# A change to a kernel

A Trainium2 kernel in raw Bass. Each change is traced through the code before it is run; then its result is given, and at the end why.

## The inputs

From the reference program:

~~~python
kernel_name = 'mk_gnn_resnorm_d1_gnn_r32_f2fc92'
~~~

The reference program's inputs, by name, type and shape:

~~~text
x: float32 [3125, 160]
src: int32 [103125]
dst: int32 [103125]
edge_attr_4: float32 [103125, 4]
edge_attr_64: float32 [103125, 64]
node_vec1: float32 [3125, 1]
L0_gnn_lin1_ws: float32 [64, 64]
L0_gnn_lin1_wv: float32 [32, 32]
L0_gnn_fc_w1: float32 [64, 64]
L0_gnn_fc_w2: float32 [64, 224]
L0_gnn_sc_ws: float32 [64, 96]
L0_gnn_sc_wv: float32 [32, 32]
L0_gnn_lin2_ws: float32 [96, 96]
L0_gnn_lin2_wv: float32 [128, 32]
~~~

## The kernel

This version passes the check below. Parts that the changes do not touch are left out, as marked.

~~~python
import math
import numpy as np
import concourse.bass as bass
from concourse import mybir
from concourse.alu_op_type import AluOpType as ALU
F32 = mybir.dt.float32
I32 = mybir.dt.int32
ACT = mybir.ActivationFunctionType
AX = mybir.AxisListType
P = 128
S_CH, V_CH = 64, 32
FEAT = S_CH + 3 * V_CH
HID = 64
W_COLS = 2 * S_CH + 3 * V_CH
O_S = 96
O_ALL = O_S + 3 * V_CH
COMP = 4
WINDOW = 32
PROD = 2 * S_CH + 9 * V_CH
TILES = 7
UNIT = TILES * P
STEPS = [(0, 1), (2, 3), (4, 5), (6,)]
GROUPS = [(ab, ts) for ts in STEPS for ab in (0, 1)]
NG = len(GROUPS)
ORDER = [(ab, t) for ab, ts in GROUPS for t in ts]
SLOTS = len(ORDER)
FIRST = [sum(len(ts) for _, ts in GROUPS[:g]) for g in range(NG)]
PAIR_ATTR = SLOTS * COMP
INDEX_COLS = [(FIRST[2 * q], FIRST[2 * q + 1] + len(STEPS[q])) for q in range(len(STEPS))]
HALF = FIRST[4]
HALVES = [(0, 4 * P), (4 * P, UNIT)]
C_PA = 0
C_PB = C_PA + P
C_W1 = C_PB + P
C_W2 = C_W1 + P
C_OUT = C_W2 + W_COLS
OUT_S = V_CH
OUT_V = (P, P + V_CH, 0)
TERMS = [(0, P), (OUT_S, P + V_CH), (OUT_S, P + V_CH), (0, P), (2 * V_CH, P), (2 * V_CH, P), (0, P)]
TERM_AT = [C_OUT + sum(n for _, n in TERMS[:t]) for t in range(len(TERMS))]
W_PACK = C_OUT + sum(n for _, n in TERMS)
CROSS = [(0, 2, -1, 1), (1, 0, -1, 2), (1, 2, 1, 0), (2, 0, 1, 1), (0, 1, 1, 2), (2, 1, -1, 0)]
def build(nc, xa_d, xb_d, x_d, src_d, dst_tiles_d, dst_units_d, attr_d, edges_d, node_d, weights_d, out_d, n_nodes, n_edges):
    node_tiles = math.ceil((n_nodes + 1) / P)
    NN = node_tiles * P
    n_units = dst_units_d.shape[0]
# ... lines 47 to 50 left out
    EMPTY = tuple(j for j, (ab, t) in enumerate(ORDER)
                  if (2 * (pairs - 1) + ab) * UNIT + t * P >= n_edges)
    assert n_nodes <= last_base and 0 < last_rows <= P
    sb = lambda name, shape, dt=F32: nc.alloc_sbuf_tensor(name, shape, dt)
    sem = nc.alloc_semaphore
# ... lines 56 to 62 left out
    index = [sb(f"index{q}", [P, b - a], I32) for q, (a, b) in enumerate(INDEX_COLS)]
    ident = sb("ident", [P, P])
    ones = sb("ones", [P, P])
    iota = sb("iota", [P, WINDOW])
    sums_1 = sb("sums_1", [P, NN])
    sums_v = sb("sums_v", [P, 6 * NN])
    lo = sb("lo", [n_units, 1])
    hi = sb("hi", [n_units, 1])
    span = sb("span", [n_units, 1], I32)
# ... lines 72 to 76 left out
    total = sb("total", [P, 1])
    base_i = sb("base_i", [P, n_units], I32)
    passes_i = sb("passes_i", [P, pairs + 1], I32)
    ARENA = 2 * NN + node_tiles * FEAT
    arena = sb("arena", [P, ARENA])
    xa = arena[:, 0:NN]
    xb = arena[:, NN:2 * NN]
    h_all = arena[:, 2 * NN:].rearrange("p (i c) -> p i c", c=FEAT)
    at = [0]
    def cut(n):
        at[0] += n
        assert at[0] <= ARENA
        return arena[:, at[0] - n:at[0]]
    sums_sb = cut(2 * PROD).rearrange("p (u c) -> p u c", u=2)
    onehot = cut(SLOTS * WINDOW)
    y_at = at[0]
    gathered = cut(SLOTS * FEAT).rearrange("p (j c) -> p j c", c=FEAT)
    products = cut(NG * 2 * PROD).rearrange("p (g t c) -> p g t c", g=NG, t=2)
    y_all = arena[:, y_at:y_at + node_tiles * FEAT].rearrange("p (i c) -> p i c", c=FEAT)
    Y_FIRST = SLOTS
    selector = sb("selector", [P, SLOTS * P])
    hidden = sb("hidden", [P, UNIT])
    small = sb("small", [P, 2 * O_S + 2 * FEAT + 2 * 6])
# ... lines 100 to 105 left out
    banks = [nc.alloc_psum_tensor(f"bank{i}", [P, 512], F32) for i in range(8)]
    w_ps = banks[0:4]
    sums_ps = banks[4:6]
# ... lines 109 to 113 left out
    table = nc.dram_tensor("h_table", [NN, FEAT], F32, kind="Internal").ap()
    X_SPLIT = (0, 4, 10, 17, node_tiles)
    TABLE_SPLIT = (0, 11, 21, node_tiles)
    WEIGHT_SPLIT = (0, C_W1, C_OUT, W_PACK)
    NORM_SPLIT = (0, 9, node_tiles - 8, node_tiles)
    s_weights = [sem(f"{what}_weights_loaded") for what in ("projection", "mlp", "output")]
    s_nodes = sem("node_attr_loaded")
    s_x = [sem(f"x_loaded{i}") for i in range(len(X_SPLIT) - 1)]
# ... lines 122 to 124 left out
    s_ones = sem("ones_made")
    s_const = sem("constants_made")
    s_const_step = sem("constant_steps")
    s_lin1 = sem("lin1_scaled")
    s_out_w = sem("output_weights_scaled")
    s_xb_zero = sem("x_b_rows_zeroed")
    s_h_mm = sem("h_multiplied")
# ... lines 132 to 150 left out
    s_turned = sem("sums_transposed")
    s_added = sem("sums_added")
    s_zeroed = sem("accumulators_zeroed")
    s_xsum = sem("x_placed_in_accumulators")
    s_xr = [sem("first_x_rows_loaded"), sem("last_x_rows_loaded")]
    s_fin = sem("output_multiplied")
    s_gate = sem("gate_ready")
# ... lines 158 to 163 left out
    s_out = sem("output_stored")
    def w_of(rows, col, n):
        return weights[rows[0]:rows[1], col:col + n]
    def passes_of(eng, v):
        return eng.value_load(passes_i[0:1, bass.ds(v, 1)], min_val=1, max_val=max_passes)
    def counted(eng, reg):
        return eng.snap(reg, min_val=0, max_val=pairs * max_passes)
    WARM_UP = 8
    STORE_SPLIT = (0, 9, node_tiles - 8, node_tiles - 4, node_tiles - 1)
    NORM_DVE = node_tiles - 6
    def batch_parts(a, b):
        if b < node_tiles:
            return [(P, a, b)]
        return [(P, a, b - 1), (last_rows, b - 1, b)]
    def normalise(eng, i):
        rows = last_rows if i == node_tiles - 1 else P
        y = y_all[0:rows, i, :]
        return eng.tensor_scalar(y, y, moments[0:rows, 2 * i:2 * i + 1], std[0:rows, i:i + 1],
                                 ALU.subtract, ALU.mult)
    with nc.Block() as block:
        @block.sync
        def _(sp):
            def load_weights(k):
                a, b = WEIGHT_SPLIT[k:k + 2]
                sp.dma_start(weights[:, a:b], weights_d[:, a:b]).then_inc(s_weights[k], 16)
            def load_x(k):
                a, b = (t * P for t in X_SPLIT[k:k + 2])
                sp.dma_start(xa[:, a:b], xa_d[:, a:b]).then_inc(s_x[k], 16)
                sp.dma_start(xb[3 * V_CH:P, a:b], xb_d[:, a:b]).then_inc(s_x[k], 16)
            load_weights(0)
            load_x(0)
            load_x(1)
# ... lines 196 to 203 left out
            with sp.register("sync_iteration") as reg:
                sp.reg_mov(reg, 0)
                with sp.Fori(0, pairs) as v:
                    n = passes_of(sp, v)
                    with sp.Fori(0, n):
# ... lines 209 to 214 left out
                        for q, (a, b) in enumerate(INDEX_COLS):
                            sp.wait_ge(s_prod, it * NG + 2 * (q + 1))
                            sp.dma_start(index[q][:, :],
                                         src_d[bass.ds(v, 1), :, a:b].rearrange("a p n -> (a p) n"))\
# ... lines 219 to 224 left out
                for half, (a, b) in enumerate(HALVES):
                    sp.wait_ge(s_hid_mm, it * 2 + (half + 1))
                    sp.dma_start(edges[:, a:b], edges_d[pairs - 1, :, a:b]).then_inc(s_edges[half], 16)
                sp.dma_start(sums_1[S_CH:P, :], xa_d[0:S_CH, :]).then_inc(s_xsum, 16)
                for i, v_i in enumerate((xa_d[S_CH:S_CH + V_CH, :], xa_d[S_CH + V_CH:P, :], xb_d)):
                    sp.dma_start(sums_v[3 * V_CH:P, 2 * i * NN:(2 * i + 1) * NN], v_i).then_inc(s_xsum, 16)
                sp.wait_ge(s_prod, it * NG + NG)
                sp.dma_start(y_all[:, 0:Y_FIRST, :], x_d[0:Y_FIRST * P, :].rearrange("(i p) c -> p i c", p=P))\
                  .then_inc(s_xr[0], 16)
                sp.wait_ge(s_agg, it * NG + NG)
            full = node_tiles - 1
            sp.dma_start(y_all[:, Y_FIRST:full, :],
                         x_d[Y_FIRST * P:full * P, :].rearrange("(i p) c -> p i c", p=P)).then_inc(s_xr[1], 16)
            sp.dma_start(y_all[0:last_rows, full, :], x_d[full * P:n_nodes, :]).then_inc(s_xr[1], 16)
            for a, b in zip(STORE_SPLIT, STORE_SPLIT[1:]):
# ... lines 240 to 242 left out
                sp.dma_start(out_d[a * P:b * P, :].rearrange("(i p) c -> p i c", p=P), y_all[:, a:b, :])\
                  .then_inc(s_out, 16)
            sp.wait_ge(s_norm_v, node_tiles - NORM_DVE)
            sp.dma_start(out_d[full * P:n_nodes, :], y_all[0:last_rows, full, :]).then_inc(s_out, 16)
            sp.wait_ge(s_out, len(STORE_SPLIT) * 16)
        @block.gpsimd
        def _(pool):
            pool.memset(ones[:, :], 1.0).then_inc(s_ones, 1)
            pool.memset(xb[0:3 * V_CH, :], 0.0).then_inc(s_xb_zero, 1)
            pool.memset(eps[:, :], 1e-5).then_inc(s_const, 1)
            pool.memset(ident[:, :], 0.0).then_inc(s_const_step, 1)
            pool.wait_ge(s_const_step, 1)
            pool.affine_select(out=ident[:, :], in_=ident[:, :], compare_op=ALU.not_equal, fill=1.0, base=0,
                               pattern=[[-1, P]], channel_multiplier=1).then_inc(s_const, 1)
            pool.iota(iota[:, :], pattern=[[1, WINDOW]], base=0, channel_multiplier=0,
                      allow_small_or_imprecise_dtypes=True).then_inc(s_const, 1)
            pool.memset(sums_v[0:3 * V_CH, :], 0.0).then_inc(s_zeroed, 1)
            pool.wait_ge(s_ctl, 1)
            def gather_pair(v, reg, empty):
                n = passes_of(pool, v)
                with pool.Fori(0, n):
                    it = counted(pool, reg)
                    for g, (ab, ts) in enumerate(GROUPS):
                        if g % 2 == 0:
                            pool.wait_ge(s_index[g // 2], it * 16 + 16)
                        pool.wait_ge(s_prod, it * NG + (g + 1))
                        pool.sem_inc(s_slot, 1)
                        for j in range(FIRST[g], FIRST[g] + len(ts)):
                            col = j - INDEX_COLS[g // 2][0]
                            rows = 16 if j in empty else P
                            pool.wait_ge(s_table, 3 * 16)
                            pool.indirect_dma_start(
                                out=gathered[0:rows, j, :], out_offset=None, in_=table,
                                in_offset=bass.IndirectOffsetOnAxis(ap=index[g // 2][0:rows, col:col + 1], axis=0))\
                                .then_inc(s_gather[j], 16)
                    pool.reg_add(reg, reg, 1)
            with pool.register("pool_iteration") as reg:
                pool.reg_mov(reg, 0)
                with pool.Fori(0, pairs - 1) as v:
                    gather_pair(v, reg, ())
                gather_pair(pairs - 1, reg, EMPTY)
            for b in range(len(NORM_SPLIT) - 1):
                pool.wait_ge(s_rstd, b + 1)
                for i in range(NORM_SPLIT[b], min(NORM_SPLIT[b + 1], NORM_DVE)):
                    normalise(nc.gpsimd, i).then_inc(s_norm, 1)
        @block.scalar
        def _(act):
            act.dma_start(node_attr[:, :], node_d).then_inc(s_nodes, 16)
            act.wait_ge(s_nodes, 16)
            for i in range(node_tiles):
                act.wait_ge(s_h_mm, i + 1)
                nc.scalar.activation(h_all[:, i, :], w_ps[i % 4][:, 0:FEAT], ACT.Copy, scale=node_attr[:, i:i + 1])\
                  .then_inc(s_h_sb, 1)
                if i + 1 in TABLE_SPLIT:
                    a = TABLE_SPLIT[TABLE_SPLIT.index(i + 1) - 1]
                    act.wait_ge(s_h_sb, i + 1)
                    act.dma_start(table[a * P:(i + 1) * P, :].rearrange("(i p) c -> p i c", p=P),
                                  h_all[:, a:i + 1, :]).then_inc(s_table, 16)
            def silu(k, half, first):
                a, b = HALVES[half]
                act.wait_ge(s_hid_mm, k * 2 + (half + 3))
                if not first:
                    act.wait_ge(s_w, (k - 1) * NG + 4 * (half + 1))
                nc.scalar.activation(hidden[:, a:b], hidden_ps[:, 0:b - a], ACT.Silu, scale=1 / math.sqrt(HID))\
                  .then_inc(s_hid, 1)
            silu(0, 0, True)
            silu(0, 1, True)
            act.wait_ge(s_ctl, 1)
            n_it = act.value_load(passes_i[0:1, pairs:pairs + 1], min_val=pairs, max_val=pairs * max_passes)
            with act.Fori(0, n_it) as it:
                silu(it + 1, 0, False)
                silu(it + 1, 1, False)
                for u in (0, 1):
                    act.wait_ge(s_agg, it * NG + (2 * NG - 1 + u))
                    act.wait_ge(s_turned, it * 2 + (u + 1))
                    nc.scalar.activation(sums_sb[:, u, :], sums_ps[u][:, 0:PROD], ACT.Copy)\
                      .then_inc(s_copied[u], 1)
            for i in range(node_tiles):
                rows = last_rows if i == node_tiles - 1 else P
                act.wait_ge(s_fin, i + 1)
                if i >= 2:
                    act.wait_ge(s_yv, i - 1)
                nc.scalar.activation(gate_sb[0:rows, i % 2, :], out_ps[i % len(out_ps)][0:rows, OUT_S:OUT_S + O_S],
                                     ACT.Sigmoid, scale=node_attr[0:rows, i:i + 1]).then_inc(s_gate, 1)
                if i + 1 == node_tiles or i in NORM_SPLIT[1:]:
                    b = node_tiles if i + 1 == node_tiles else i
                    a = NORM_SPLIT[NORM_SPLIT.index(b) - 1]
                    act.wait_ge(s_mom, b)
                    variance = moments[:, :].rearrange("p (i m) -> p i m", m=2)[:, :, 1]
                    for r, lo_tile, hi_tile in batch_parts(a, b):
                        last = nc.scalar.activation(std[0:r, lo_tile:hi_tile], variance[0:r, lo_tile:hi_tile],
                                                    ACT.Sqrt, bias=eps[0:r, :])
                    last.then_inc(s_std, 1)
        @block.vector
        def _(dve):
            chain = [0]
            def link(ins):
                chain[0] += 1
                ins.then_inc(s_chain, 1)
                dve.wait_ge(s_chain, chain[0])
            def scale(rows, col, n, by):
                w = w_of(rows, col, n)
                return nc.vector.tensor_scalar(w, w, by, None, ALU.mult)
            dve.sem_inc(s_prod, NG)
            dve.sem_inc(s_added, 2)
            dve.wait_ge(s_weights[0], 16)
            scale((0, S_CH), C_PA, P, 1 / math.sqrt(S_CH))
            scale((S_CH, P), C_PA, P, 1 / math.sqrt(V_CH))
            scale((3 * V_CH, P), C_PB, P, 1 / math.sqrt(V_CH)).then_inc(s_lin1, 1)
            dve.wait_ge(s_dstu, 16)
            nc.vector.tensor_reduce(lo[:, :], dst_units[:, :], AX.X, ALU.min)
            link(nc.vector.tensor_reduce(hi[:, :], dst_units[:, :], AX.X, ALU.max))
# ... lines 355 to 360 left out
            nc.vector.tensor_scalar(diag[:, 0:n_units], eye, lo[:, 0:1], None, ALU.mult)
            nc.vector.tensor_scalar(diag[:, n_units:], eye, passes[:, 0:1], None, ALU.mult).then_inc(s_diag, 1)
            dve.wait_ge(s_rows, 1)
            link(nc.vector.tensor_copy(unit_rows[:, :], turned[:, 0:2 * n_units]))
# ... lines 365 to 383 left out
            dve.wait_ge(s_weights[2], 16)
            c = 1 / math.sqrt(HID) / math.sqrt(16.0)
            width = lambda a, b: sum(n for _, n in TERMS[a:b])
            scale((0, S_CH), TERM_AT[0], width(0, 1), c / math.sqrt(96.0))
            scale((S_CH, P), TERM_AT[0], width(0, 1), 1 / math.sqrt(S_CH))
            scale((0, V_CH), TERM_AT[1], width(1, 4), c / math.sqrt(128.0))
            scale((V_CH, 2 * V_CH), TERM_AT[1], width(1, 4), c / math.sqrt(96.0) / math.sqrt(3.0))
            scale((3 * V_CH, P), TERM_AT[1], width(1, 4), 1 / math.sqrt(V_CH))
            scale((0, 2 * V_CH), TERM_AT[4], width(4, 7), c / math.sqrt(128.0))
            rows = (2 * V_CH, 3 * V_CH)
            c3 = c / math.sqrt(128.0) / math.sqrt(2.0)
            for i in range(3):
                scale(rows, TERM_AT[1 + i], width(1 + i, 2 + i), CROSS[2 * i][2] * c3)
            for k in range(3):
                last = scale(rows, TERM_AT[4 + k], width(4 + k, 5 + k), CROSS[5 - 2 * k][2] * c3)
            last.then_inc(s_out_w, 1)
            nc.vector.memset(sums_1[0:S_CH, :], 0.0).then_inc(s_zeroed, 1)
            dve.wait_ge(s_h_mm, node_tiles)
            nc.vector.memset(sums_sb[:, 0, :], 0.0).then_inc(s_copied[0], 1)
            nc.vector.memset(sums_sb[:, 1, :], 0.0).then_inc(s_copied[1], 1)
            def multiply(it, g):
                ab, ts = GROUPS[g]
                n, j0 = len(ts), FIRST[g]
                w = w_ps[g % 4]
                dve.wait_ge(s_w, it * NG + (g + 1))
                dve.wait_ge(s_agg, it * NG + (g + 1))
                for k in range(n):
                    dve.wait_ge(s_gather[j0 + k], it * 16 + 16)
                wv = w[:, 0:n * W_COLS].rearrange("p (t c) -> p t c", t=n)
                es = gathered[:, j0:j0 + n, 0:S_CH].rearrange("p t (a c) -> p t a c", a=1)\
                    .to_broadcast([P, n, 2, S_CH])
                nc.vector.tensor_tensor(
                    products[:, g, 0:n, 0:2 * S_CH].rearrange("p t (a c) -> p t a c", a=2),
                    wv[:, :, 0:2 * S_CH].rearrange("p t (a c) -> p t a c", a=2), es, ALU.mult)
                for k in range(n):
                    kinds = wv[:, k, 2 * S_CH:].rearrange("p (i a c) -> p i a c", i=1, a=3)\
                        .to_broadcast([P, 3, 3, V_CH])
                    ev = gathered[:, j0 + k, S_CH:].rearrange("p (i a c) -> p i a c", i=3, a=1)\
                        .to_broadcast([P, 3, 3, V_CH])
                    last = nc.vector.tensor_tensor(
                        products[:, g, k, 2 * S_CH:].rearrange("p (i a c) -> p i a c", i=3, a=3),
                        kinds, ev, ALU.mult)
                last.then_inc(s_prod, 1)
            def hot_of(half):
                n = (HALF, SLOTS - HALF)[half]
                return n, onehot[:, half * HALF * WINDOW:(half * HALF + n) * WINDOW].rearrange("p (j n) -> p j n", n=WINDOW)
            def point(it, v, half):
                n, hot = hot_of(half)
                r = rel[:, bass.ds(v * SLOTS + half * HALF, n)].rearrange("p (j n) -> p j n", n=1)\
                    .to_broadcast([P, n, WINDOW])
                io = iota[:, :].rearrange("p (j n) -> p j n", j=1).to_broadcast([P, n, WINDOW])
                dve.wait_ge(s_rel, it + 1)
                nc.vector.tensor_tensor(hot, io, r, ALU.is_equal).then_inc(s_onehot, 1)
            def select(it, v, half):
                n, hot = hot_of(half)
                a = half * HALF
                dve.wait_ge(s_onehot, it * 2 + (half + 1))
                dve.wait_ge(s_attr, v * 16 + 16)
                dve.wait_ge(s_agg, it * NG + 4 * (half + 1))
                e = attr[:, bass.ds((v * SLOTS + a) * COMP, n * COMP)].rearrange("p (j k n) -> p j k n", k=COMP, n=1)\
                    .to_broadcast([P, n, COMP, WINDOW])
                nc.vector.tensor_tensor(
                    selector[:, a * P:(a + n) * P].rearrange("p (j k n) -> p j k n", k=COMP, n=WINDOW),
                    hot.rearrange("p j (k n) -> p j k n", k=1).to_broadcast([P, n, COMP, WINDOW]), e, ALU.mult)\
                    .then_inc(s_sel, 1)
            def add_sums(it, u, base, bank=turned_ps):
                dve.wait_ge(s_turned, it * 2 + (u + 1))
                dve.wait_ge(s_added, it * 2 + (u + 2))
                def add(tensor, r0, src0, rows, set0, set_step, n_sets, off, stride):
                    ps = bass.AP(bank, src0 * 512 + off, [[512, rows], [stride, n_sets], [1, WINDOW]])
                    acc = tensor[r0:r0 + rows, :].rearrange("p (s n) -> p s n", n=NN)\
                        [:, set0:set0 + set_step * (n_sets - 1) + 1:set_step, bass.ds(base, WINDOW)]
                    return nc.vector.tensor_tensor(acc, ps, acc, ALU.add)
                k0 = WINDOW
                add(sums_1, 0, 0, S_CH, 0, 1, 1, 0, P)
                add(sums_v, 0, S_CH, S_CH, 1, 2, 3, k0 + 2 * WINDOW, -WINDOW)
                add(sums_v, 0, 0, V_CH, 0, 2, 3, P, P)
                add(sums_v, V_CH, V_CH, V_CH, 0, 2, 3, P + k0, P + WINDOW)
                add(sums_v, 2 * V_CH, 2 * V_CH, V_CH, 0, 1, 4, P + k0 + 2 * WINDOW, 2 * WINDOW)
                add(sums_v, 2 * V_CH, 2 * V_CH, V_CH, 4, 1, 2, P + k0 + WINDOW, 2 * P).then_inc(s_added, 1)
            dve.wait_ge(s_zeroed, 2)
            with dve.register("vector_iteration") as reg, dve.register("window_a") as window_a, \
                    dve.register("window_b") as window_b:
# ... lines 467 to 471 left out
                def move_window(v, u, j):
                    start = dve.value_load(base_i[0:1, bass.ds(v * 2 + u, 1)], min_val=0, max_val=n_nodes)
                    dve.reg_alu(windows[u], start + j * WINDOW, last_base, ALU.min)
                with dve.Fori(0, pairs) as v:
                    n = passes_of(dve, v)
                    with dve.Fori(0, n) as j:
# ... lines 478 to 492 left out
                        r = rel[:, bass.ds(v * SLOTS, SLOTS)]
                        nc.vector.tensor_scalar(r, r, -float(WINDOW), None, ALU.add).then_inc(s_rel, 1)
                        multiply(it, 6)
                        multiply(it, 7)
# ... lines 497 to 500 left out
            for i in range(node_tiles):
# ... lines 502 to 511 left out
                nc.vector.scalar_tensor_tensor(out=t[:, 0:S_CH], in0=o[0:rows, OUT_S:OUT_S + S_CH], scalar=a,
                                               in1=gate[:, 0:S_CH], op0=ALU.mult, op1=ALU.mult)
                vectors = t[:, S_CH:].rearrange("p (d k) -> p k d", k=3)
                for k, n in ((0, 2), (2, 1)):
                    last = nc.vector.scalar_tensor_tensor(
                        out=vectors[:, k:k + n, :],
                        in0=o[0:rows, OUT_V[k]:OUT_V[k] + n * V_CH].rearrange("p (k d) -> p k d", k=n), scalar=a,
                        in1=gate[:, S_CH:].rearrange("p (k d) -> p k d", k=1).to_broadcast([rows, n, V_CH]),
                        op0=ALU.mult, op1=ALU.mult)
                link(last)
                y = y_all[0:rows, i, :]
                nc.vector.tensor_tensor(y, y, t, ALU.add).then_inc(s_yv, 1)
                dve.wait_ge(s_yv, i + 1)
                link(nc.vector.bn_stats(bn[0:rows, i % 2, :], y))
                nc.vector.bn_aggr(moments[0:rows, 2 * i:2 * i + 2], bn[0:rows, i % 2, :]).then_inc(s_mom, 1)
                if i + 1 == node_tiles or i - 1 in NORM_SPLIT[1:]:
                    b = NORM_SPLIT.index(node_tiles if i + 1 == node_tiles else i - 1)
                    dve.wait_ge(s_std, b)
                    for r, a, z in batch_parts(NORM_SPLIT[b - 1], NORM_SPLIT[b]):
                        last = nc.vector.reciprocal(std[0:r, a:z], std[0:r, a:z])
                    last.then_inc(s_rstd, 1)
                    if NORM_SPLIT[b] > NORM_DVE:
                        dve.wait_ge(s_rstd, b)
# ... lines 535 to 537 left out
        def _(pe):
            pe.sem_inc(s_agg, NG)
            pe.sem_inc(s_hid_mm, 2)
            UNIT_ROWS_AFTER = node_tiles // 2
            pe.wait_ge(s_ones, 1)
            for _ in range(WARM_UP):
                nc.tensor.matmul(turned[:, 0:P], ones[:, :], ones[:, :], start=True, stop=True)
            pe.wait_ge(s_lin1, 1)
            pe.wait_ge(s_xb_zero, 1)
            for i in range(node_tiles):
                n0 = i * P
                if i in X_SPLIT:
                    pe.wait_ge(s_x[X_SPLIT.index(i)], 32)
                if i == UNIT_ROWS_AFTER:
                    pe.wait_ge(s_diag, 1)
                    nc.tensor.matmul(turned[:, 0:2 * n_units], ones[0:n_units, :], diag[:, :], start=True,
                                     stop=True).then_inc(s_rows, 1)
                if i >= 4:
                    pe.wait_ge(s_h_sb, i - 3)
                o = w_ps[i % 4]
                nc.tensor.matmul(o[:, 0:P], xa[:, n0:n0 + P], w_of((0, P), C_PA, P),
                                 start=True, stop=False, skip_group_check=True)
                nc.tensor.matmul(o[:, FEAT - P:FEAT], xb[:, n0:n0 + P], w_of((0, P), C_PB, P),
                                 start=False, stop=True, skip_group_check=True).then_inc(s_h_mm, 1)
            def hidden_half(k, half, first=False):
                a, b = HALVES[half]
                pe.wait_ge(s_edges[half], k * 16 + 16)
                if first:
                    pe.wait_ge(s_weights[1], 16)
                if half or not first:
                    pe.wait_ge(s_hid, k * 2 + half)
                nc.tensor.matmul(hidden_ps[:, 0:b - a], w_of((0, P), C_W1, P), edges[:, a:b], start=True, stop=True)\
                  .then_inc(s_hid_mm, 1)
            def mlp_pair(it, q):
                pe.wait_ge(s_hid, it * 2 + (1 + q // 2))
                pe.wait_ge(s_prod, it * NG + (2 * q + 6))
                for k, t in enumerate(STEPS[q]):
                    for ab in (0, 1):
                        r = slice(ab * HID, (ab + 1) * HID)
                        last = nc.tensor.matmul(w_ps[(2 * q + ab) % 4][:, k * W_COLS:(k + 1) * W_COLS],
                                                hidden[r, t * P:(t + 1) * P],
                                                w_of((r.start, r.stop), C_W2, W_COLS), start=True, stop=True)
                        if k == len(STEPS[q]) - 1:
                            last.then_inc(s_w, 1)
            def sum_group(it, g):
                ab, ts = GROUPS[g]
                if g % 4 == 0:
                    pe.wait_ge(s_sel, it * 2 + (1 + g // 4))
                if g < 2:
                    pe.wait_ge(s_copied[ab], it + 1)
                pe.wait_ge(s_prod, it * NG + (NG + g + 1))
                for k, t in enumerate(ts):
                    j = FIRST[g] + k
                    last = nc.tensor.matmul(sums_ps[ab][:, 0:PROD], selector[:, j * P:(j + 1) * P],
                                            products[:, g, k, :], start=(t == 0), stop=(t == TILES - 1))
                last.then_inc(s_agg, 1)
            def turn(it, u, last_b=False):
                pe.wait_ge(s_copied[u], it + 1)
                if last_b:
                    pe.wait_ge(s_hid, it * 2 + 2)
                else:
                    pe.wait_ge(s_added, it * 2 + (u + 2))
                to = last_turned_ps if last_b else turned_ps
                nc.tensor.transpose(to[:, 0:P], sums_sb[:, u, 0:2 * S_CH], ident[:, :])
                for i in range(3):
                    c0 = 2 * S_CH + i * 3 * V_CH
                    last = nc.tensor.transpose(to[0:3 * V_CH, (i + 1) * P:(i + 2) * P],
                                               sums_sb[:, u, c0:c0 + 3 * V_CH], ident[:, :])
                last.then_inc(s_turned, 1)
            hidden_half(0, 0, True)
            hidden_half(0, 1, True)
            mlp_pair(0, 0)
            pe.wait_ge(s_ctl, 1)
            n_it = pe.value_load(passes_i[0:1, pairs:pairs + 1], min_val=pairs, max_val=pairs * max_passes)
            with pe.Fori(0, n_it) as it:
# ... lines 613 to 629 left out
            turn(n_it, 1, last_b=True)
            pe.wait_ge(s_added, n_it * 2 + 4)
            pe.wait_ge(s_out_w, 1)
            pe.wait_ge(s_xsum, 4 * 16)
            for i in range(node_tiles):
                if i >= len(out_ps):
                    pe.wait_ge(s_yv, i - len(out_ps) + 1)
                o = out_ps[i % len(out_ps)]
                n0 = i * P
                sums = [sums_1[:, n0:n0 + P]]
                for c in range(3):
                    sums.append(sums_v[:, 2 * c * NN + n0:2 * c * NN + n0 + P])
                for k in range(3):
                    m0 = (5 - 2 * k) * NN + n0
                    sums.append(sums_v[0:3 * V_CH, m0:m0 + P])
                for t, (col, width) in enumerate(TERMS):
                    last = nc.tensor.matmul(o[:, col:col + width], sums[t],
                                            w_of((0, sums[t].shape[0]), TERM_AT[t], width), start=(t == 0),
                                            stop=(t == len(TERMS) - 1), skip_group_check=True)
                last.then_inc(s_fin, 1)
def kernel(x, src, dst, edge_attr_4, edge_attr_64, node_vec1, L0_gnn_lin1_ws, L0_gnn_lin1_wv, L0_gnn_fc_w1,
           L0_gnn_fc_w2, L0_gnn_sc_ws, L0_gnn_sc_wv, L0_gnn_lin2_ws, L0_gnn_lin2_wv):
# ... lines 652 to 656 left out
    l1s, l1v, scs, scv = map(arr, (L0_gnn_lin1_ws, L0_gnn_lin1_wv, L0_gnn_sc_ws, L0_gnn_sc_wv))
    l2s, l2v = map(arr, (L0_gnn_lin2_ws, L0_gnn_lin2_wv))
    n, e = x.shape[0], src.shape[0]
    tiles = math.ceil((n + 1) / P)
    NN = tiles * P
    pairs = math.ceil(e / (2 * UNIT))
    e_pad = pairs * 2 * UNIT
    def padded(v, fill=0):
        out = np.full((e_pad,) + v.shape[1:], fill, v.dtype)
        out[:e] = v
        return out
    def by_tile(v):
        v = v.reshape((pairs, 2, TILES, P) + v.shape[1:])
        v = np.stack([v[:, ab, t] for ab, t in ORDER], axis=1)
        return np.ascontiguousarray(np.swapaxes(v, 1, 2))
# ... lines 672 to 678 left out
    vectors = x[:, S_CH:].reshape(n, V_CH, 3).transpose(2, 1, 0)
    xa = np.zeros((P, NN), x.dtype)
    xa[:S_CH, :n] = x[:, :S_CH].T
    xa[S_CH:, :n] = vectors[:2].reshape(2 * V_CH, n)
    xb = np.zeros((V_CH, NN), x.dtype)
# ... lines 684 to 691 left out
    w[:S_CH, C_PA:C_PA + S_CH] = l1s
    w[S_CH:S_CH + V_CH, C_PA + S_CH:C_PA + S_CH + V_CH] = l1v
    w[S_CH + V_CH:, C_PA + S_CH + V_CH:C_PA + P] = l1v
    w[3 * V_CH:, C_PB + P - V_CH:C_PB + P] = l1v
    def place(term, row, col, block):
        c = TERM_AT[term] + col - TERMS[term][0]
        w[row:row + block.shape[0], c:c + block.shape[1]] = block
    place(0, 0, OUT_S, l2s[:S_CH])
    place(0, S_CH, OUT_S, scs)
    for i in range(3):
        place(1 + i, 0, OUT_V[i], l2v[S_CH:S_CH + V_CH])
        place(1 + i, V_CH, OUT_S, l2s[S_CH:])
        place(1 + i, 2 * V_CH, OUT_V[CROSS[2 * i][3]], l2v[S_CH + V_CH:])
        place(1 + i, 3 * V_CH, OUT_V[i], scv)
        place(4 + i, 0, OUT_V[i], l2v[:S_CH])
        place(4 + i, 2 * V_CH, OUT_V[CROSS[5 - 2 * i][3]], l2v[S_CH + V_CH:])
    arrays = {"xa": xa, "xb": xb, "x": x, "src": src_t, "dst_tiles": dst_t,
              "dst_units": dst_p.reshape(pairs * 2, UNIT), "attr": attr_t, "edges": edges, "node": node, "weights": w}
    nc = bacc.Bacc("TRN2", target_bir_lowering=False, num_devices=1)
    args = [nc.dram_tensor(f"{k}_dram", v.shape, mybir.dt.from_np(v.dtype), kind="ExternalInput").ap()
            for k, v in arrays.items()]
    out = nc.dram_tensor("out_dram", x.shape, F32, kind="ExternalOutput").ap()
# ... lines 714 to 717 left out
~~~

## The check

Each version is built for the chip and then run in the instruction-level simulator with its race detector on. The run must end, and the outputs must be finite and agree with the reference within bounds. A version can fail by a data race, a semaphore race, a deadlock, NaN or inf, wrong values, a read of memory that it has not written, or a refusal by the build. The simulator fills memory that was never written with NaN and refuses most reads of bytes that still belong to an earlier tile.

## Change 1, to the kernel above

~~~diff
--- before.py
+++ after.py
@@ -17,6 +17,14 @@
 COMP = 4
 WINDOW = 32
 PROD = 2 * S_CH + 9 * V_CH
+KIND_STEP = 5 * V_CH
+AT_ES = 3 * V_CH
+MOVED = [(0, (0, 1, 5 * V_CH), V_CH),
+         (5 * V_CH, (3 * V_CH, 3, 2 * V_CH), 0),
+         (6 * V_CH, (0, 1, 7 * V_CH), 0),
+         (6 * V_CH, (0, 1, 6 * V_CH), 0)]
+SUMS = 7 * V_CH
+TAIL = 4 * V_CH
 TILES = 7
 UNIT = TILES * P
 STEPS = [(0, 1), (2, 3), (4, 5), (6,)]
@@ -34,12 +42,11 @@
 C_W1 = C_PB + P
 C_W2 = C_W1 + P
 C_OUT = C_W2 + W_COLS
-OUT_S = V_CH
-OUT_V = (P, P + V_CH, 0)
-TERMS = [(0, P), (OUT_S, P + V_CH), (OUT_S, P + V_CH), (0, P), (2 * V_CH, P), (2 * V_CH, P), (0, P)]
+OUT_S = 0
+OUT_V = tuple(O_S + i * V_CH for i in range(3))
+TERMS = [(0, O_S + 2 * V_CH), (O_S, 3 * V_CH), (0, OUT_V[1]), (0, OUT_V[2]), (0, O_ALL), (O_S, 3 * V_CH), (0, O_ALL)]
 TERM_AT = [C_OUT + sum(n for _, n in TERMS[:t]) for t in range(len(TERMS))]
 W_PACK = C_OUT + sum(n for _, n in TERMS)
-CROSS = [(0, 2, -1, 1), (1, 0, -1, 2), (1, 2, 1, 0), (2, 0, 1, 1), (0, 1, 1, 2), (2, 1, -1, 0)]
 def build(nc, xa_d, xb_d, x_d, src_d, dst_tiles_d, dst_units_d, attr_d, edges_d, node_d, weights_d, out_d, n_nodes, n_edges):
     node_tiles = math.ceil((n_nodes + 1) / P)
     NN = node_tiles * P
@@ -64,8 +71,10 @@
     ident = sb("ident", [P, P])
     ones = sb("ones", [P, P])
     iota = sb("iota", [P, WINDOW])
-    sums_1 = sb("sums_1", [P, NN])
-    sums_v = sb("sums_v", [P, 6 * NN])
+    xa = sb("xa", [P, NN])
+    acc_k = sb("acc_k", [P, COMP * NN])
+    acc_c = sb("acc_c", [P, 2 * NN])
+    xb = acc_k[:, 0:NN]
     lo = sb("lo", [n_units, 1])
     hi = sb("hi", [n_units, 1])
     span = sb("span", [n_units, 1], I32)
@@ -77,20 +86,19 @@
     total = sb("total", [P, 1])
     base_i = sb("base_i", [P, n_units], I32)
     passes_i = sb("passes_i", [P, pairs + 1], I32)
-    ARENA = 2 * NN + node_tiles * FEAT
+    ARENA = 2 * SUMS + SLOTS * WINDOW + SLOTS * FEAT + NG * 2 * PROD
     arena = sb("arena", [P, ARENA])
-    xa = arena[:, 0:NN]
-    xb = arena[:, NN:2 * NN]
-    h_all = arena[:, 2 * NN:].rearrange("p (i c) -> p i c", c=FEAT)
+    h_all = arena[:, ARENA - node_tiles * FEAT:].rearrange("p (i c) -> p i c", c=FEAT)
     at = [0]
     def cut(n):
         at[0] += n
         assert at[0] <= ARENA
         return arena[:, at[0] - n:at[0]]
-    sums_sb = cut(2 * PROD).rearrange("p (u c) -> p u c", u=2)
+    sums_sb = cut(2 * SUMS).rearrange("p (u c) -> p u c", u=2)
     onehot = cut(SLOTS * WINDOW)
     y_at = at[0]
     gathered = cut(SLOTS * FEAT).rearrange("p (j c) -> p j c", c=FEAT)
+    products_at = at[0]
     products = cut(NG * 2 * PROD).rearrange("p (g t c) -> p g t c", g=NG, t=2)
     y_all = arena[:, y_at:y_at + node_tiles * FEAT].rearrange("p (i c) -> p i c", c=FEAT)
     Y_FIRST = SLOTS
@@ -151,7 +159,7 @@
     s_turned = sem("sums_transposed")
     s_added = sem("sums_added")
     s_zeroed = sem("accumulators_zeroed")
-    s_xsum = sem("x_placed_in_accumulators")
+    s_sums_zero = sem("unit_sums_zeroed")
     s_xr = [sem("first_x_rows_loaded"), sem("last_x_rows_loaded")]
     s_fin = sem("output_multiplied")
     s_gate = sem("gate_ready")
@@ -189,7 +197,7 @@
             def load_x(k):
                 a, b = (t * P for t in X_SPLIT[k:k + 2])
                 sp.dma_start(xa[:, a:b], xa_d[:, a:b]).then_inc(s_x[k], 16)
-                sp.dma_start(xb[3 * V_CH:P, a:b], xb_d[:, a:b]).then_inc(s_x[k], 16)
+                sp.dma_start(xb[0:V_CH, a:b], xb_d[:, a:b]).then_inc(s_x[k], 16)
             load_weights(0)
             load_x(0)
             load_x(1)
@@ -225,9 +233,6 @@
                 for half, (a, b) in enumerate(HALVES):
                     sp.wait_ge(s_hid_mm, it * 2 + (half + 1))
                     sp.dma_start(edges[:, a:b], edges_d[pairs - 1, :, a:b]).then_inc(s_edges[half], 16)
-                sp.dma_start(sums_1[S_CH:P, :], xa_d[0:S_CH, :]).then_inc(s_xsum, 16)
-                for i, v_i in enumerate((xa_d[S_CH:S_CH + V_CH, :], xa_d[S_CH + V_CH:P, :], xb_d)):
-                    sp.dma_start(sums_v[3 * V_CH:P, 2 * i * NN:(2 * i + 1) * NN], v_i).then_inc(s_xsum, 16)
                 sp.wait_ge(s_prod, it * NG + NG)
                 sp.dma_start(y_all[:, 0:Y_FIRST, :], x_d[0:Y_FIRST * P, :].rearrange("(i p) c -> p i c", p=P))\
                   .then_inc(s_xr[0], 16)
@@ -248,7 +253,7 @@
         @block.gpsimd
         def _(pool):
             pool.memset(ones[:, :], 1.0).then_inc(s_ones, 1)
-            pool.memset(xb[0:3 * V_CH, :], 0.0).then_inc(s_xb_zero, 1)
+            pool.memset(xb[2 * V_CH:P, :], 0.0).then_inc(s_xb_zero, 1)
             pool.memset(eps[:, :], 1e-5).then_inc(s_const, 1)
             pool.memset(ident[:, :], 0.0).then_inc(s_const_step, 1)
             pool.wait_ge(s_const_step, 1)
@@ -256,7 +261,8 @@
                                pattern=[[-1, P]], channel_multiplier=1).then_inc(s_const, 1)
             pool.iota(iota[:, :], pattern=[[1, WINDOW]], base=0, channel_multiplier=0,
                       allow_small_or_imprecise_dtypes=True).then_inc(s_const, 1)
-            pool.memset(sums_v[0:3 * V_CH, :], 0.0).then_inc(s_zeroed, 1)
+            pool.memset(acc_k[:, NN:], 0.0).then_inc(s_zeroed, 1)
+            pool.memset(acc_c[:, :], 0.0).then_inc(s_zeroed, 1)
             pool.wait_ge(s_ctl, 1)
             def gather_pair(v, reg, empty):
                 n = passes_of(pool, v)
@@ -315,7 +321,7 @@
                 for u in (0, 1):
                     act.wait_ge(s_agg, it * NG + (2 * NG - 1 + u))
                     act.wait_ge(s_turned, it * 2 + (u + 1))
-                    nc.scalar.activation(sums_sb[:, u, :], sums_ps[u][:, 0:PROD], ACT.Copy)\
+                    nc.scalar.activation(sums_sb[:, u, :], sums_ps[u][:, 0:SUMS], ACT.Copy)\
                       .then_inc(s_copied[u], 1)
             for i in range(node_tiles):
                 rows = last_rows if i == node_tiles - 1 else P
@@ -345,10 +351,11 @@
                 return nc.vector.tensor_scalar(w, w, by, None, ALU.mult)
             dve.sem_inc(s_prod, NG)
             dve.sem_inc(s_added, 2)
+            nc.vector.memset(xb[V_CH:2 * V_CH, :], 0.0).then_inc(s_xb_zero, 1)
             dve.wait_ge(s_weights[0], 16)
             scale((0, S_CH), C_PA, P, 1 / math.sqrt(S_CH))
             scale((S_CH, P), C_PA, P, 1 / math.sqrt(V_CH))
-            scale((3 * V_CH, P), C_PB, P, 1 / math.sqrt(V_CH)).then_inc(s_lin1, 1)
+            scale((0, V_CH), C_PB, P, 1 / math.sqrt(V_CH)).then_inc(s_lin1, 1)
             dve.wait_ge(s_dstu, 16)
             nc.vector.tensor_reduce(lo[:, :], dst_units[:, :], AX.X, ALU.min)
             link(nc.vector.tensor_reduce(hi[:, :], dst_units[:, :], AX.X, ALU.max))
@@ -384,21 +391,24 @@
             dve.wait_ge(s_weights[2], 16)
             c = 1 / math.sqrt(HID) / math.sqrt(16.0)
             width = lambda a, b: sum(n for _, n in TERMS[a:b])
-            scale((0, S_CH), TERM_AT[0], width(0, 1), c / math.sqrt(96.0))
-            scale((S_CH, P), TERM_AT[0], width(0, 1), 1 / math.sqrt(S_CH))
-            scale((0, V_CH), TERM_AT[1], width(1, 4), c / math.sqrt(128.0))
-            scale((V_CH, 2 * V_CH), TERM_AT[1], width(1, 4), c / math.sqrt(96.0) / math.sqrt(3.0))
-            scale((3 * V_CH, P), TERM_AT[1], width(1, 4), 1 / math.sqrt(V_CH))
-            scale((0, 2 * V_CH), TERM_AT[4], width(4, 7), c / math.sqrt(128.0))
-            rows = (2 * V_CH, 3 * V_CH)
+            low, mid, high = (0, V_CH), (V_CH, 2 * V_CH), (2 * V_CH, P)
+            scale((0, S_CH), TERM_AT[0], width(0, 1), 1 / math.sqrt(S_CH))
+            scale((S_CH, P), TERM_AT[0], width(0, 1), 1 / math.sqrt(V_CH))
+            scale(low, TERM_AT[1], width(1, 2), 1 / math.sqrt(V_CH))
+            scale(mid, TERM_AT[1], width(1, 2), c / math.sqrt(128.0))
+            scale(high, TERM_AT[1], width(1, 5), c / math.sqrt(128.0))
+            scale((0, S_CH), TERM_AT[2], width(2, 5), c / math.sqrt(96.0) / math.sqrt(3.0))
             c3 = c / math.sqrt(128.0) / math.sqrt(2.0)
-            for i in range(3):
-                scale(rows, TERM_AT[1 + i], width(1 + i, 2 + i), CROSS[2 * i][2] * c3)
-            for k in range(3):
-                last = scale(rows, TERM_AT[4 + k], width(4 + k, 5 + k), CROSS[5 - 2 * k][2] * c3)
-            last.then_inc(s_out_w, 1)
-            nc.vector.memset(sums_1[0:S_CH, :], 0.0).then_inc(s_zeroed, 1)
-            dve.wait_ge(s_h_mm, node_tiles)
+            scale(low, TERM_AT[5], width(5, 6), -c3)
+            scale(mid, TERM_AT[5], width(5, 6), c3)
+            scale((2 * V_CH, 3 * V_CH), TERM_AT[5], width(5, 6), -c3)
+            scale((3 * V_CH, P), TERM_AT[5], width(5, 6), c3)
+            scale(low, TERM_AT[6], width(6, 7), c3)
+            scale(mid, TERM_AT[6], width(6, 7), -c3)
+            scale(high, TERM_AT[6], width(6, 7), c / math.sqrt(96.0)).then_inc(s_out_w, 1)
+            nc.vector.memset(sums_ps[0][:, 0:SUMS], 0.0).then_inc(s_sums_zero, 1)
+            nc.vector.memset(sums_ps[1][:, 0:SUMS], 0.0).then_inc(s_sums_zero, 1)
+            dve.wait_ge(s_sums_zero, 2)
             nc.vector.memset(sums_sb[:, 0, :], 0.0).then_inc(s_copied[0], 1)
             nc.vector.memset(sums_sb[:, 1, :], 0.0).then_inc(s_copied[1], 1)
             def multiply(it, g):
@@ -413,16 +423,16 @@
                 es = gathered[:, j0:j0 + n, 0:S_CH].rearrange("p t (a c) -> p t a c", a=1)\
                     .to_broadcast([P, n, 2, S_CH])
                 nc.vector.tensor_tensor(
-                    products[:, g, 0:n, 0:2 * S_CH].rearrange("p t (a c) -> p t a c", a=2),
+                    products[:, g, 0:n, AT_ES:].rearrange("p t (a c) -> p t a c", a=2)[:, :, :, 0:S_CH],
                     wv[:, :, 0:2 * S_CH].rearrange("p t (a c) -> p t a c", a=2), es, ALU.mult)
                 for k in range(n):
-                    kinds = wv[:, k, 2 * S_CH:].rearrange("p (i a c) -> p i a c", i=1, a=3)\
+                    kinds = wv[:, k, 2 * S_CH:].rearrange("p (a i c) -> p a i c", a=3, i=1)\
                         .to_broadcast([P, 3, 3, V_CH])
-                    ev = gathered[:, j0 + k, S_CH:].rearrange("p (i a c) -> p i a c", i=3, a=1)\
+                    ev = gathered[:, j0 + k, S_CH:].rearrange("p (a i c) -> p a i c", a=1, i=3)\
                         .to_broadcast([P, 3, 3, V_CH])
                     last = nc.vector.tensor_tensor(
-                        products[:, g, k, 2 * S_CH:].rearrange("p (i a c) -> p i a c", i=3, a=3),
-                        kinds, ev, ALU.mult)
+                        bass.AP(arena, products_at + (2 * g + k) * PROD,
+                                [[ARENA, P], [KIND_STEP, 3], [V_CH, 3], [1, V_CH]]), kinds, ev, ALU.mult)
                 last.then_inc(s_prod, 1)
             def hot_of(half):
                 n = (HALF, SLOTS - HALF)[half]
@@ -449,18 +459,12 @@
             def add_sums(it, u, base, bank=turned_ps):
                 dve.wait_ge(s_turned, it * 2 + (u + 1))
                 dve.wait_ge(s_added, it * 2 + (u + 2))
-                def add(tensor, r0, src0, rows, set0, set_step, n_sets, off, stride):
-                    ps = bass.AP(bank, src0 * 512 + off, [[512, rows], [stride, n_sets], [1, WINDOW]])
-                    acc = tensor[r0:r0 + rows, :].rearrange("p (s n) -> p s n", n=NN)\
-                        [:, set0:set0 + set_step * (n_sets - 1) + 1:set_step, bass.ds(base, WINDOW)]
+                def add(tensor, sets, col):
+                    ps = bass.AP(bank, col, [[512, P], [WINDOW, sets], [1, WINDOW]])
+                    acc = tensor[:, :].rearrange("p (s n) -> p s n", n=NN)[:, :, bass.ds(base, WINDOW)]
                     return nc.vector.tensor_tensor(acc, ps, acc, ALU.add)
-                k0 = WINDOW
-                add(sums_1, 0, 0, S_CH, 0, 1, 1, 0, P)
-                add(sums_v, 0, S_CH, S_CH, 1, 2, 3, k0 + 2 * WINDOW, -WINDOW)
-                add(sums_v, 0, 0, V_CH, 0, 2, 3, P, P)
-                add(sums_v, V_CH, V_CH, V_CH, 0, 2, 3, P + k0, P + WINDOW)
-                add(sums_v, 2 * V_CH, 2 * V_CH, V_CH, 0, 1, 4, P + k0 + 2 * WINDOW, 2 * WINDOW)
-                add(sums_v, 2 * V_CH, 2 * V_CH, V_CH, 4, 1, 2, P + k0 + WINDOW, 2 * P).then_inc(s_added, 1)
+                add(acc_k, COMP, 0)
+                add(acc_c, 2, TAIL).then_inc(s_added, 1)
             dve.wait_ge(s_zeroed, 2)
             with dve.register("vector_iteration") as reg, dve.register("window_a") as window_a, \
                     dve.register("window_b") as window_b:
@@ -512,12 +516,10 @@
                 nc.vector.scalar_tensor_tensor(out=t[:, 0:S_CH], in0=o[0:rows, OUT_S:OUT_S + S_CH], scalar=a,
                                                in1=gate[:, 0:S_CH], op0=ALU.mult, op1=ALU.mult)
                 vectors = t[:, S_CH:].rearrange("p (d k) -> p k d", k=3)
-                for k, n in ((0, 2), (2, 1)):
-                    last = nc.vector.scalar_tensor_tensor(
-                        out=vectors[:, k:k + n, :],
-                        in0=o[0:rows, OUT_V[k]:OUT_V[k] + n * V_CH].rearrange("p (k d) -> p k d", k=n), scalar=a,
-                        in1=gate[:, S_CH:].rearrange("p (k d) -> p k d", k=1).to_broadcast([rows, n, V_CH]),
-                        op0=ALU.mult, op1=ALU.mult)
+                last = nc.vector.scalar_tensor_tensor(
+                    out=vectors, in0=o[0:rows, OUT_V[0]:O_ALL].rearrange("p (k d) -> p k d", k=3), scalar=a,
+                    in1=gate[:, S_CH:].rearrange("p (k d) -> p k d", k=1).to_broadcast([rows, 3, V_CH]),
+                    op0=ALU.mult, op1=ALU.mult)
                 link(last)
                 y = y_all[0:rows, i, :]
                 nc.vector.tensor_tensor(y, y, t, ALU.add).then_inc(s_yv, 1)
@@ -543,7 +545,7 @@
             for _ in range(WARM_UP):
                 nc.tensor.matmul(turned[:, 0:P], ones[:, :], ones[:, :], start=True, stop=True)
             pe.wait_ge(s_lin1, 1)
-            pe.wait_ge(s_xb_zero, 1)
+            pe.wait_ge(s_xb_zero, 2)
             for i in range(node_tiles):
                 n0 = i * P
                 if i in X_SPLIT:
@@ -588,8 +590,14 @@
                 pe.wait_ge(s_prod, it * NG + (NG + g + 1))
                 for k, t in enumerate(ts):
                     j = FIRST[g] + k
-                    last = nc.tensor.matmul(sums_ps[ab][:, 0:PROD], selector[:, j * P:(j + 1) * P],
-                                            products[:, g, k, :], start=(t == 0), stop=(t == TILES - 1))
+                    for c, (first, (step, count, length), to) in enumerate(MOVED):
+                        moving = bass.AP(arena, products_at + (2 * g + k) * PROD + first,
+                                         [[ARENA, P], [step, count], [1, length]] if count > 1
+                                         else [[ARENA, P], [1, length]])
+                        last = nc.tensor.matmul(
+                            sums_ps[ab][c * WINDOW:(c + 1) * WINDOW, to:to + count * length],
+                            selector[:, j * P + c * WINDOW:j * P + (c + 1) * WINDOW], moving,
+                            start=(t == 0), stop=(t == TILES - 1))
                 last.then_inc(s_agg, 1)
             def turn(it, u, last_b=False):
                 pe.wait_ge(s_copied[u], it + 1)
@@ -598,11 +606,14 @@
                 else:
                     pe.wait_ge(s_added, it * 2 + (u + 2))
                 to = last_turned_ps if last_b else turned_ps
-                nc.tensor.transpose(to[:, 0:P], sums_sb[:, u, 0:2 * S_CH], ident[:, :])
-                for i in range(3):
-                    c0 = 2 * S_CH + i * 3 * V_CH
-                    last = nc.tensor.transpose(to[0:3 * V_CH, (i + 1) * P:(i + 2) * P],
-                                               sums_sb[:, u, c0:c0 + 3 * V_CH], ident[:, :])
+                nc.tensor.transpose(to[:, 0:P], sums_sb[:, u, 0:TAIL], ident[:, :])
+                rest = sums_sb[:, u, TAIL:]
+                outer = rest.rearrange("p (b c) -> p b c", c=V_CH)[:, 0:3:2, :]
+                for k, at_set, r0, cols in ((1, 0, 0, rest[:, 0:S_CH]), (3, 0, S_CH, rest[:, 0:S_CH]),
+                                            (2, 1, 0, outer), (0, 1, S_CH, rest[:, 0:S_CH])):
+                    c0 = TAIL + at_set * WINDOW
+                    last = nc.tensor.matmul(to[r0:r0 + S_CH, c0:c0 + WINDOW], cols,
+                                            ident[:, k * WINDOW:(k + 1) * WINDOW], start=True, stop=True)
                 last.then_inc(s_turned, 1)
             hidden_half(0, 0, True)
             hidden_half(0, 1, True)
@@ -630,18 +641,14 @@
             turn(n_it, 1, last_b=True)
             pe.wait_ge(s_added, n_it * 2 + 4)
             pe.wait_ge(s_out_w, 1)
-            pe.wait_ge(s_xsum, 4 * 16)
             for i in range(node_tiles):
                 if i >= len(out_ps):
                     pe.wait_ge(s_yv, i - len(out_ps) + 1)
                 o = out_ps[i % len(out_ps)]
                 n0 = i * P
-                sums = [sums_1[:, n0:n0 + P]]
-                for c in range(3):
-                    sums.append(sums_v[:, 2 * c * NN + n0:2 * c * NN + n0 + P])
-                for k in range(3):
-                    m0 = (5 - 2 * k) * NN + n0
-                    sums.append(sums_v[0:3 * V_CH, m0:m0 + P])
+                sums = [xa[:, n0:n0 + P]]
+                for acc, sets in ((acc_k, COMP), (acc_c, 2)):
+                    sums += [acc[:, c * NN + n0:c * NN + n0 + P] for c in range(sets)]
                 for t, (col, width) in enumerate(TERMS):
                     last = nc.tensor.matmul(o[:, col:col + width], sums[t],
                                             w_of((0, sums[t].shape[0]), TERM_AT[t], width), start=(t == 0),
@@ -692,19 +699,24 @@
     w[:S_CH, C_PA:C_PA + S_CH] = l1s
     w[S_CH:S_CH + V_CH, C_PA + S_CH:C_PA + S_CH + V_CH] = l1v
     w[S_CH + V_CH:, C_PA + S_CH + V_CH:C_PA + P] = l1v
-    w[3 * V_CH:, C_PB + P - V_CH:C_PB + P] = l1v
+    w[:V_CH, C_PB + P - V_CH:C_PB + P] = l1v
     def place(term, row, col, block):
         c = TERM_AT[term] + col - TERMS[term][0]
         w[row:row + block.shape[0], c:c + block.shape[1]] = block
-    place(0, 0, OUT_S, l2s[:S_CH])
-    place(0, S_CH, OUT_S, scs)
+    l2u, l2e, l2w, l2x = l2s[S_CH:], l2v[:S_CH], l2v[S_CH:S_CH + V_CH], l2v[S_CH + V_CH:]
+    place(0, 0, OUT_S, scs)
+    place(1, 0, OUT_V[2], scv)
+    for i in range(2):
+        place(0, S_CH + i * V_CH, OUT_V[i], scv)
     for i in range(3):
-        place(1 + i, 0, OUT_V[i], l2v[S_CH:S_CH + V_CH])
-        place(1 + i, V_CH, OUT_S, l2s[S_CH:])
-        place(1 + i, 2 * V_CH, OUT_V[CROSS[2 * i][3]], l2v[S_CH + V_CH:])
-        place(1 + i, 3 * V_CH, OUT_V[i], scv)
-        place(4 + i, 0, OUT_V[i], l2v[:S_CH])
-        place(4 + i, 2 * V_CH, OUT_V[CROSS[5 - 2 * i][3]], l2v[S_CH + V_CH:])
+        place(1, (1 + i) * V_CH, OUT_V[i], l2w)
+        place(2 + i, V_CH if i == 2 else 0, OUT_S, l2u)
+        place(2 + i, 2 * V_CH, OUT_V[i], l2e)
+    for b, i in enumerate((2, 1, 1, 0)):
+        place(5, b * V_CH, OUT_V[i], l2x)
+    for b, i in enumerate((2, 0)):
+        place(6, b * V_CH, OUT_V[i], l2x)
+    place(6, S_CH, OUT_S, l2s[:S_CH])
     arrays = {"xa": xa, "xb": xb, "x": x, "src": src_t, "dst_tiles": dst_t,
               "dst_units": dst_p.reshape(pairs * 2, UNIT), "attr": attr_t, "edges": edges, "node": node, "weights": w}
     nc = bacc.Bacc("TRN2", target_bir_lowering=False, num_devices=1)
~~~

### Trace

1. Inventory, in diff order.
- Constants: product layout `KIND_STEP`, `AT_ES`, `MOVED`, `SUMS`=224, `TAIL`=128; output columns `OUT_S`=0, `OUT_V`=(96,128,160); new `TERMS`.
- SBUF: `sums_1`/`sums_v` become `xa`, `acc_k` (4 NN), `acc_c` (2 NN); `xb` aliases `acc_k[:, 0:NN]`; arena recut, `h_all` at its end.
- `s_xsum` becomes `s_sums_zero`.
- SP: `xb` loads rows 0:32; four x placement DMAs removed.
- Pool: memsets of `xb[64:128]`, `acc_k[:, NN:]`, `acc_c`.
- ACT: copies 224 columns.
- DVE: `xb[32:64]` memset, scales, PSUM memsets, removed `s_h_mm` wait, `multiply` outputs, `add_sums`, gated output.
- PE: `s_xb_zero` wait 2, four matmuls per tile in `sum_group`, new `turn`, new final operands.
- Host: weight placement.

2. Product layout. Kind a, vector component i goes to 160a+32i: K0 0:96, K1 160:256, K2 320:416. `AT_ES:` spans 320 columns, split into two of 160 with the first 64 kept: ES0 96:160, ES1 256:320. Every column of PROD=416 is written, none twice. The hand-built output starts at `products_at + (2*g+k)*PROD`, with [160,3],[32,3],[1,32], last element 415. For g=7, k=0 it stays within products.

3. Partial sums, per quadrant c. c=0: products 0:160 to columns 32:192. c=1: 160:224, 256:320, 352:416 to 0:192. c=2: 192:416 to 0:224. c=3: 192:384 to 0:192. Selector columns j*128+32c match its (j k n) layout. Do the four starts clear one another? The Trainium skill's PSUM page puts the zero region at bank times quadrant; each matmul writes exactly one quadrant, at partitions 0, 32, 64, 96. At t=0 each clears its own bits; t=1..6 accumulate. Closed for the bits.

4. Holes: columns 0:32 and 192:224 of quadrant 0, and 192:224 of quadrants 1 and 3, have no matmul. ACT reads them. Who writes? `nc.vector.memset(sums_ps[0][:, 0:SUMS], 0.0)` and its twin; a start clears bits, not data, so zeros stay every trip. Order: DVE waits `s_sums_zero` 2, then signals `s_copied[u]` to 1; PE at it=0 waits `s_copied[ab]` 1; ACT waits `s_agg`, raised by PE. Ordered transitively. The bank assignment of `turned`, `hidden_ps` and `out_ps` is partly left out: kernel. `w_ps` is 0:4 and `sums_ps` is 4:6; nothing printed on PE writes `sums_ps` before `sum_group`, so no conflicting access is shown.

5. `turn`. The transpose gives `to[r, p]` = sums_sb[p, r], r<128. Then four matmuls against identity columns: set 0 (columns 128:160) rows 0:64 component 1, rows 64:128 component 3; set 1 (160:192) rows 0:64 component 2 through `outer` (blocks 0 and 2), rows 64:128 component 0. Contraction runs over all 128 partitions, so every value must be finite: step 4 supplies that, and the first trip uses the memset `sums_sb`. Output starts 0 and 64 with 64 rows are legal column positions. Later starts clear bits in the bank, but nothing accumulates. `add(acc_k, 4, 0)` and `add(acc_c, 2, 128)` read 0:192, all written.

6. The aliased `xb`: `add_sums` adds into all rows of set 0, including x rows 0:32. Does this damage x? The addend is component 0 columns 0:32, a hole holding zero. Closed. Other rows of set 0: 32:64 DVE memset, 64:128 pool memset, both before PE passes `s_xb_zero` 2, hence before `s_turned`. The x DMA completes before PE's `s_x` wait 32 per chunk. Projection reads of `xb` precede the turns on PE, and matmuls complete in order, so no read overlaps the add. Sets 1 to 3 and `acc_c` have two pool memsets raising `s_zeroed` to exactly 2; DVE waits for 2. `s_xb_zero` 2 needs both contributors, so no ambiguous meeting.

7. Arena. Sizes: 448+448+2240+6656=9792. The old assertion, 10176 ≤ 416*node_tiles, gives node_tiles ≥ 25. `h_all` starts at 5792 for 25 tiles, at 4672 for 32; products start at 3136. Does removing `dve.wait_ge(s_h_mm, node_tiles)` expose something? It guarded arena-resident `xa`, now separate. `sums_sb` (0:448) and onehot (448:896) do not meet `h_all` until about 56 tiles; the old 5248 bytes per tile within SBUF excludes that. Products overwrite `h_all`, but `multiply` waits `s_gather`, whose DMAs follow `s_table` 48: all three table stores have landed. `y_all` starts at 896 like gathered; first 14 tiles end at 3136, loaded after `s_prod`; the rest after `s_agg`. Closed.

8. Space: the seven NN are unchanged; arena shrinks by at least 384 columns; `TERMS` grows from 960 to 160+96+128+160+192+96+192=1024, 64 columns. Net smaller.

9. Weights against rows. Term 0: s to scs, vx and vy to `OUT_V[0]`, `OUT_V[1]`. Term 1: rows 0:32 vz to `OUT_V[2]`; rows 32,64,96 are K0 for x,y,z with l2w. Terms 2..4: dot needs K1 ev_i with attr_i: component 1 row 0, component 2 row 0 (ev1), component 3 row 32 (ev2), as `V_CH if i == 2 else 0` selects. Rows 64:128 ES1 to `OUT_V[i]`.

10. Cross terms. Term 5 rows: ev1·a0 to z, minus; ev2·a0 to y, plus; ev0·a2 to y, minus; ev1·a2 to x, plus. Host (2,1,1,0) and signs -,+,-,+ agree. Term 6: ev0·a1 to z plus, ev2·a1 to x minus, ES0 to scalars at c/sqrt(96). All six products match the old `CROSS`. Each nonzero block is scaled once: `high` over width(1,5) supplies terms 1 to 4. Projection's C_PB block moved to rows 0:32 together with its scale. The initialisation of `w` is left out; the earlier sparse placement already relied on its other entries.

11. Final matmuls: term 0 starts with columns 0:160; 160:192 has cleared bits, so term 1 overwrites there and adds in 96:160. Terms reach 192 = `O_ALL`. The gate reads 0:96, the vectors 96:192 as three blocks. `xa` was complete before projection. `s_xsum` has no remaining wait.

12. Legality: the c=1 moving operand has shape [P,3,64] against a 192-column output, and `outer` is a two-block stationary operand. Element counts (192, 64) agree and partitions step one row; all outputs stay within a bank. The Trainium skill does not say whether a builder compares shapes, nor how the group check views open groups in neighbouring quadrants. These remain the residual uncertainty.

13. Weighing: no fault follows from the printed lines. The riskiest new access is the add over x rows in `acc_k` set 0, closed by the `sums_ps` memsets and `MOVED[0]` starting at column 32. Forecast: it passes.

Verdict before the run: it passes the check (chance of passing: 86 in 100).

### Result

The version was refused by the build.

~~~text
AssertionError: matmul: the stationary operand (lhsT) lowers to [[9792, 128], [64, 2], [1, 32]], which must be a [K, M] pattern with exactly one free dimension (got 3 dims including the partition dim); slice or rearrange lhsT so its free dims merge (the compiler back end: "RHS AP can only have one free dimension")
  line 726, in kernel: build(nc, *args, out, n, e)
  line 539, in build: @block.tensor
  line 625, in _: turn(it, 0)
  line 615, in turn: last = nc.tensor.matmul(to[r0:r0 + S_CH, c0:c0 + WINDOW], cols,
~~~

## Trying a fix

The build refuses the stationary operand of a matmul in `turn`: it lowers to [[9792, 128], [64, 2], [1, 32]], and only one free dimension is allowed. The row step 9792 is `ARENA`. The operand is `outer`, added by the change: `[:, 0:3:2, :]` takes blocks 0 and 2 of the 96 columns of `rest`, so 32-column runs lie 64 apart and cannot merge. Step 12 named this operand but cleared it on its element count, 64. A repair must deliver both blocks through operands with one free dimension. Two matmuls of 32 columns each, into partitions 0:32 and 32:64, do so without moving `sums_sb`, `MOVED` or the weights. Every other printed stationary slice is a plain column range; the two-dimensional pattern in `sum_group` is a moving operand.

~~~diff
--- before.py
+++ after.py
@@ -609,9 +609,9 @@
                 nc.tensor.transpose(to[:, 0:P], sums_sb[:, u, 0:TAIL], ident[:, :])
                 rest = sums_sb[:, u, TAIL:]
-                outer = rest.rearrange("p (b c) -> p b c", c=V_CH)[:, 0:3:2, :]
-                for k, at_set, r0, cols in ((1, 0, 0, rest[:, 0:S_CH]), (3, 0, S_CH, rest[:, 0:S_CH]),
-                                            (2, 1, 0, outer), (0, 1, S_CH, rest[:, 0:S_CH])):
+                for k, at_set, r0, a, n in ((1, 0, 0, 0, S_CH), (3, 0, S_CH, 0, S_CH),
+                                            (2, 1, 0, 0, V_CH), (2, 1, V_CH, 2 * V_CH, V_CH),
+                                            (0, 1, S_CH, 0, S_CH)):
                     c0 = TAIL + at_set * WINDOW
-                    last = nc.tensor.matmul(to[r0:r0 + S_CH, c0:c0 + WINDOW], cols,
+                    last = nc.tensor.matmul(to[r0:r0 + n, c0:c0 + WINDOW], rest[:, a:a + n],
                                             ident[:, k * WINDOW:(k + 1) * WINDOW], start=True, stop=True)
                 last.then_inc(s_turned, 1)
~~~

Each stationary operand is now one contiguous column range, so the refusal goes. Block 0 lands on partitions 0:32 and block 2 on 32:64 of set 1, the rows term 6 expects. The two starts clear separate quadrants, and `last` remains the component 0 matmul, so `s_turned` counts as before. The remaining risk is in `sum_group`, which the stop in `turn(it, 0)` may have hidden: its [P, 3, 64] moving operand and its neighbouring open groups. A pass is likely. Chance of passing: 77 in 100.

The patched version failed with a data race.

~~~text
RaceCondition: Serialization hazard (Pool instruction with Q7 core 4 writing SBUF partitions 64-79 then Pool instruction with Q7 core 0 writing SBUF partitions 64-79): the earlier instruction is Pool instruction #5 and engine Pool is only synchronized with Pool instructions through #4 when the current instruction issues; two Q7 cores both reading, or both writing, the same 16 SBUF partitions at the same time can corrupt data and hang the Pool engine (seen on trn2 hardware). Make the Pool engine wait for the earlier instruction's completion before it issues the current one.
Earlier instruction:
I-200 :  PL Memset out=[dt.float32@ones_set:[[128, 128], [1, 128]]] mode=Const constant=1065353216  update:S[ones_made]++1
Current instruction:
I-201 :  PL Memset out=[dt.float32@acc_k_set+819200:[[12800, 64], [1, 3200]]] mode=Const constant=0  update:S[x_b_rows_zeroed]++1
~~~

### A second try, on top of the first

The refusal of the stationary operand is gone; the build now completes, and a race that it hid shows. I-200, the Pool memset of `ones`, starts at partition 0, so Q7 core 4 writes partitions 64-79. I-201 is the memset of `xb`, now `xb[2 * V_CH:P, :]`: its 64 rows start at partition 64, and cores are counted from there, so core 0 writes the same 16. The old memset started at 0. No wait separates the two; Pool is known to be done only through #4, while `ones` is #5. The slip recurs one line on: `eps` and `ident` start at 0 again. Pool must wait on both sides. `s_ones` at 1 covers the first; `s_xb_zero` at 2 covers the second, since a count of 1 could be the DVE memset.

~~~diff
--- before.py
+++ after.py
@@ -254,5 +254,7 @@
         def _(pool):
             pool.memset(ones[:, :], 1.0).then_inc(s_ones, 1)
+            pool.wait_ge(s_ones, 1)
             pool.memset(xb[2 * V_CH:P, :], 0.0).then_inc(s_xb_zero, 1)
+            pool.wait_ge(s_xb_zero, 2)
             pool.memset(eps[:, :], 1e-5).then_inc(s_const, 1)
             pool.memset(ident[:, :], 0.0).then_inc(s_const_step, 1)
~~~

Pool finishes `ones` before the shifted memset and finishes that before `eps`; the other printed Pool compute operands start at partition 0. The DVE memset that supplies the other count of `s_xb_zero` precedes every DVE wait printed, and depends on nothing from Pool, so no cycle arises. Both increments are counted by both waits for 2. The remaining risk is a later race, likely around the PSUM memsets or the recut arena, that this early stop hid. Chance of passing: 80 in 100.

The patched version passed the check.

The run confirms that both messages are gone and that the operand split and the Pool waits hold together; the version was not run on a chip. The two tries together cure both faults. Neither wait was tested alone. Waiting for `s_xb_zero` at 2 also holds Pool's `eps` memset for the Vector memset of `xb[V_CH:2 * V_CH, :]`, an overlap given up. A second Vector memset could zero the last 64 rows instead, removing both Pool waits; that version was not run.

## Why change 1 failed

The rule on the stationary operand comes from the build's message, which attributes it to the compiler back end. Before the change `turn` gave its transposes plain column ranges of `sums_sb`, so no such pattern arose. A moving operand is not bound by it: `MOVED[1]` keeps two free dims in the version that passes.

The refusal hid a second fault. The Trainium skill's GPSIMD page says that consecutive Pool instructions are no barrier between Q7 cores. Cores are counted from the operand's start partition, so two Pool compute instructions that start differently can put two cores on the same 16 partitions, and where both cores read or both write them, they need a completion wait or an explicit drain between them. Before the change every printed Pool compute operand started at partition 0, so each group of partitions kept its core.

On a chip. The build refuses this version, so no program exists and nothing reaches a chip.

The trace in hindsight. Step 12 went wrong. It named `outer` as "a two-block stationary operand" and then accepted it because "Element counts (192, 64) agree and partitions step one row". Equal counts do not show that an access pattern is legal, and the step treated the moving and the stationary operand alike. Step 5 had already passed over the operand, checking output starts 0 and 64 but not the pattern of `outer`. The slice `[:, 0:3:2, :]` with `c=V_CH` printed the answer: step 64 against a run of 32.

Step 1 listed the Pool memset of `xb[64:128]`, and step 6 checked only that it came before PE passes `s_xb_zero` at 2, and so before `s_turned`. Neither compared its start partition with the memsets of `ones` and `eps` on either side, which write the same partitions from a start of 0. Step 13 therefore concluded too soon that no fault followed from the printed lines. Its riskiest access, the add over x rows, was not the one that failed: the patched version keeps that add and passes.

To carry over. When a change feeds a matmul a strided or block-selected stationary operand, write out its [step, count] list and check that the free dims merge into one. A moving operand with several free dims gives no licence for the stationary one.
